# A change to a kernel

A Trainium2 kernel in raw Bass. Each change is traced through the code before it is run; then its result is given, and at the end why.

## The inputs

The reference program's inputs, by name, type and shape:

~~~text
L0_attn_x: float32 [4, 512, 128]
L0_attn_w_qkv: float32 [128, 384]
L0_attn_w_proj: float32 [128, 128]
L0_ffn_Wg: float32 [8, 128, 128]
L0_ffn_Wu: float32 [8, 128, 128]
L0_ffn_Wd: float32 [8, 128, 128]
L0_ffn_Wr: float32 [128, 8]
L0_ffn_temperature: float32 [1]
L1_attn_Wq: float32 [128, 128]
L1_attn_bq: float32 [128]
L1_attn_Wk: float32 [128, 128]
L1_attn_bk: float32 [128]
L1_attn_Wv: float32 [128, 128]
L1_attn_bv: float32 [128]
L1_attn_Wo: float32 [128, 128]
L1_attn_bo: float32 [128]
L1_ffn_router_w: float32 [32, 128]
L1_ffn_router_bias: float32 [32]
L1_ffn_gate_w: float32 [32, 128, 128]
L1_ffn_up_w: float32 [32, 128, 128]
L1_ffn_down_w: float32 [32, 128, 128]
L1_ffn_sgate_w: float32 [512, 128]
L1_ffn_sup_w: float32 [512, 128]
L1_ffn_sdown_w: float32 [128, 512]
~~~

## The kernel

This version passes the check below. Parts that the changes do not touch are left out, as marked.

~~~python
import math
from contextlib import ExitStack
import numpy as np
import concourse.bass as bass
from concourse import mybir
F32 = mybir.dt.float32
F32R = mybir.dt.float32r
U32 = mybir.dt.uint32
I32 = mybir.dt.int32
ALU = mybir.AluOpType
ACT = mybir.ActivationFunctionType
AX = mybir.AxisListType.X
P = 128
class Signal:
    def __init__(self, sem, step=1):
        self.sem, self.step, self.base = sem, step, 0
        self.inc = sem, step
# ... lines 18 to 21 left out
def build(nc, a, out):
    B, S, D = a["x"].shape
    T = B * S
    NT = T // P
    TB = S // P
    GW = 4 * P
    NG = T // GW
    PE, DVE, SCL, POOL, SP = nc.tensor, nc.vector, nc.scalar, nc.gpsimd, nc.sync
    with ExitStack() as ctx:
        def sb(name, shape, dt=F32, scope=ctx):
            return scope.enter_context(nc.sbuf_tensor(name, shape, dt))
        def signal(name, step=1):
            return Signal(ctx.enter_context(nc.semaphore(name)), step)
        banks = ctx.enter_context(nc.psum_tensor("banks", [P, 8, 512], F32))
        bank = [banks[:, n, :] for n in range(8)]
# ... lines 37 to 39 left out
        xn = rows_x[:, :, 0:D]
        xnT = sb("xnT", [P, T])
        ident = sb("ident", [P, P])
# ... lines 43 to 47 left out
        ones, before = sb("ones", [P, P]), sb("before", [P, P])
# ... lines 49 to 79 left out
        bq1, bk1, bv1 = (load_small(n, [D, 1], a[n].rearrange("(d o) -> d o", o=1)) for n in ("bq", "bk", "bv"))
        bo1 = load_small("bo", [P, D], a["bo"].rearrange("(o d) -> o d", o=1).broadcast_to([P, D]))
        smalls = small_loaded(n_small[0])
        def constants():
            POOL.memset(ident[:, :], 0.0).then_inc(*pool_const.inc)
# ... lines 85 to 88 left out
            POOL.memset(ones[:, :], 1.0).then_inc(*pool_const.inc)
# ... lines 90 to 143 left out
        def keep_busy(n, b):
            for _ in range(n):
                PE.matmul(b[:, 0:3 * D], ident[:, :], wqkv[:, :], start=True, stop=True)
        def keep_warm(n, b):
            for _ in range(n):
                PE.matmul(b[:, 0:P], ident[:, :], ident[:, :], start=True, stop=True)
# ... lines 150 to 157 stand in the diff
                for t in ts:
                    last = DVE.bn_stats(out=stats[:, t, :], in_=x[:, t, :])
                DV(last)
                for t in ts:
                    last = DVE.bn_aggr(out=mv[:, t, :], in_=stats[:, t, :])
                DV(last)
                DVE.tensor_scalar(rstd[:, 4 * g:4 * g + 4], mv[:, 4 * g:4 * g + 4, 1], 1e-5, None, ALU.add).then_inc(*var_ready.inc)
            def power(self, g):
                r = rstd[:, 4 * g:4 * g + 4]
                POOL.wait_ge(*var_ready(self.order[g] + 1))
                POOL.tensor_tensor(r, r, mhalf[:, 4 * g:4 * g + 4], ALU.pow).then_inc(*rstd_ready.inc)
            def normalise(self, g):
                DVE.wait_ge(*rstd_ready(self.order[g] + 1))
                if self.first:
                    DVE.wait_ge(*norms[self.first // NG - 1].transposed(g))
                for t in range(4 * g, 4 * g + 4):
# ... lines 174 to 181 stand in the diff
                    last = PE.transpose(bank[6][:, t * P:(t + 1) * P], xn[:, 4 * g + t, :], ident[:, :])
                last.then_inc(*xT_transposed.inc)
            def copy(self, g):
# ... lines 185 to 194 stand in the diff
                self.w = sb(f"w{name}", [P, 3, P], F32, scope)
                self.high, self.low = (sb(f"w_{n}{name}", [P, 2, P], F32R, scope) for n in ("high", "low"))
        kept = [Expert(f"{n}") for n in range(4)]
        sg = [sb(f"sg{p}", [P, GW]) for p in range(2)]
        hT = [sb(f"hT{p}", [P, GW]) for p in range(2)]
# ... lines 200 to 204 left out
        gate_done, up_done, down_done = signal("gate_done"), signal("up_done"), signal("down_done")
        silu_done, hidden_done, added = signal("silu_done"), signal("hidden_done"), signal("added")
# ... lines 207 to 214 left out
        class FFN0:
# ... lines 216 to 218 left out
            def logits(g, norm):
                PE.wait_ge(*norm.ready(g))
# ... lines 221 to 226 left out
            def scalar_route(n):
# ... lines 228 to 230 left out
                SCL.activation(z, z, ACT.Tanh, scale=0.5).then_inc(*route_exp_done.inc)
                SCL.wait_ge(*route_exp_done(3 * n + 1))
                SCL.activation(fb, z, ACT.Abs, scale=0.5, bias=off_center[:, 0:1]).then_inc(*route_exp_done.inc)
                SCL.wait_ge(*route_exp_done(3 * n + 2))
                SCL.activation(fb, fb, ACT.Tanh, scale=-1.0 / 0.6).then_inc(*route_exp_done.inc)
# ... lines 236 to 282 left out
        NE, TOPK, SHARED = 32, 4, 4
# ... lines 284 to 296 left out
        def clear_sorted_rows(chunks):
            for c in chunks:
                SP.dma_start(sorted_rows[c * 16 * P:(c + 1) * 16 * P, :].rearrange("(p r) w -> p r w", r=16),
                             zeros[:, :].unsqueeze(1).broadcast_to([P, 16, ROW])).then_inc(*zeroed.inc)
# ... lines 301 to 323 left out
        shared_added, combined = signal("shared_added"), signal("combined")
# ... lines 325 to 333 left out
        class Sorted:
            def __init__(self, name, scope, norm, splits, steps, ins, outs, following, output=None):
                def own_sb(n, shape, dt=F32):
                    return sb(f"{n}_{name}", shape, dt, scope)
                self.own_sb, self.scope, self.norm, self.following, self.output = own_sb, scope, norm, following, output
                self.splits, self.first, self.steps, self.ins, self.outs = splits, steps, steps + 4 * SHARED, ins, outs
                self.now = steps + 2 * SHARED
                self.so_far = own_sb("so_far", [P, NG + 1, NE])
                self.place, self.row_of = own_sb("place", [P, 4 * TOPK]), own_sb("row_of", [P, NG, 4 * TOPK], U32)
                self.taken, self.sums, self.start = own_sb("taken", [P, 2 * NE]), own_sb("sums", [P, 3, 2 * NE]), own_sb("start", [P, 3, NE])
                self.column, self.tiles_of, self.taken_row = own_sb("column", [32, 16]), own_sb("tiles_of", [32, 3, 32]), own_sb("taken_row", [P, NE])
                self.spread32 = product[0:32, :, :].rearrange("p t e -> p (t e)")[:, 0:4 * P].rearrange("p (c j) -> p c j", j=P)
                self.chosen = own_sb("chosen", [P, NE])
                self.within, self.opened = own_sb("within", [P, 2, 3, NE]), own_sb("opened", [P, 2, 3, NE])
                self.found, self.facts = own_sb("found", [P, 2, 3, 3, NE]), own_sb("facts", [P, 2, 4])
                self.power, self.whole = own_sb("power", [P, 4, TOPK]), own_sb("whole", [P, 4, TOPK])
                self.table = own_sb("table", [1, 2, 2, PAIRS_OF_TILES], I32)
                self.expert_at, self.spare_at, self.valid = (own_sb(n, [P, PAIRS_OF_TILES]) for n in ("expert_at", "spare_at", "valid"))
# ... lines 352 to 356 left out
            def scalar_split(self, g):
                cols = slice(g * GW, (g + 1) * GW)
                SCL.wait_ge(*up_done(self.first // NG * (g + 1)))
                SCL.wait_ge(*self.norm.ready(g))
                SCL.copy(x_high[:, cols], xnT[:, cols]).then_inc(*x_high_ready.inc)
# ... lines 362 to 374 stand in the diff
                ts, ids = range(4 * g, 4 * g + 4), slice(4 * g, 4 * g + 4)
                self.norm.statistics(g, updated[g])
                yield "variance"
                self.norm.normalise(g)
                yield "normalised"
                power, whole = self.power[:, :, :], self.whole[:, :, :]
# ... lines 381 to 385 left out
                DVE.tensor_tensor(power, top[:, ids, 0:TOPK], top[:, ids, 0:1].broadcast_to([P, 4, TOPK]), ALU.subtract).then_inc(*route_exp_in.inc)
# ... lines 387 to 425 left out
            def vector_low(self, g):
                cols = slice(g * GW, (g + 1) * GW)
                DVE.wait_ge(*x_high_ready(self.splits + g + 1))
                DVE.tensor_tensor(x_low[:, cols], xnT[:, cols], x_high[:, cols], ALU.subtract).then_inc(*sorted_low_ready.inc)
            def tensor_logits(self, g):
# ... lines 431 to 434 left out
                PE.wait_ge(*self.norm.ready(g))
# ... lines 436 to 455 left out
            def vector_first_table(self):
# ... lines 457 to 467 left out
                DVE.tensor_tensor(spread32[:, 1:3, :], ones[0:32, :].unsqueeze(1).broadcast_to([32, 2, P]),
                                  column[:, 2:4].unsqueeze(2).broadcast_to([32, 2, P]), ALU.mult).then_inc(*tiles_ready.inc)
# ... lines 470 to 503 left out
            def vector_facts(self, ps, facts_of_tile, V):
# ... lines 505 to 511 left out
                own = own2[:, :].unsqueeze(2).unsqueeze(3).broadcast_to([P, 2, V, NE])
# ... lines 513 to 527 left out
            def vector_diagonal(self, pairs):
                DVE.tensor_tensor(self.diagonal(pairs), ident[:, 0:pairs].unsqueeze(1).unsqueeze(1).broadcast_to([P, 2, 3, pairs]),
                                  self.facts[:, :, 0:3].unsqueeze(3).broadcast_to([P, 2, 3, pairs]), ALU.mult).then_inc(*spread_ready.inc)
# ... lines 531 to 539 left out
            def tensor_spread(self, ps, nth, pairs):
# ... lines 541 to 543 left out
                PE.matmul(ps[64:P, 0:3 * pairs], ones[:, 0:64], of_tile[:, 1, :], start=True, stop=True).then_inc(*spread_mm.inc)
# ... lines 545 to 551 left out
            def tensor_first_table(self):
# ... lines 553 to 555 left out
                PE.matmul(ps[0:32, 1:2], self.so_far[:, NG - 1, :], ones[:, 0:1], start=True, stop=True).then_inc(*count_mm.inc)
# ... lines 557 to 562 left out
            def tensor_rest_table(self):
# ... lines 564 to 566 left out
                PE.matmul(ps[0:32, 1:2], self.taken_row[0:1, :], ones[0:1, 0:1], start=True, stop=True).then_inc(*count_mm.inc)
# ... lines 568 to 570 left out
                PE.matmul(ps[:, 6 * NE:7 * NE], self.spread32[:, 0, :], ident[0:32, 0:32], start=True, stop=True).then_inc(*upto_mm.inc)
# ... lines 572 to 574 left out
            def scalar_shared(self, s):
                SCL.wait_ge(*gate_done(s + 1))
                if s > 1:
                    SCL.wait_ge(*hidden_done(s - 1))
                SCL.activation(sg[s % 2][:, :], bank[s % 2][:, :], ACT.Silu).then_inc(*silu_done.inc)
            def vector_shared(self, s):
                DVE.wait_ge(*silu_done(s + 1))
                DVE.wait_ge(*up_done(s + 1))
                if s > 1:
                    DVE.wait_ge(*down_done(s - 1))
                DVE.tensor_tensor(hT[s % 2][:, :], sg[s % 2][:, :], bank[2 + s % 2][:, :], ALU.mult).then_inc(*hidden_done.inc)
            def vector_shared_add(self, g):
                xg = x[:, 4 * g:4 * g + 4, :]
                DVE.wait_ge(*down_done(self.first + 4 * g + 4))
                DVE.scalar_tensor_tensor(out=xg, in0=bank[4 + g % 2][:, :].rearrange("p (j d) -> p j d", d=D), scalar=0.5,
                                         in1=xg, op0=ALU.mult, op1=ALU.add).then_inc(*shared_added.inc)
            def tensor_gate_up(self, s, experts, fresh=None):
                g, e = divmod(s - self.first, SHARED)
                q, cols = s % 2, slice(g * GW, (g + 1) * GW)
                if s > 1:
                    PE.wait_ge(*silu_done(s - 1))
# ... lines 596 to 600 left out
                if s > 1:
                    PE.wait_ge(*hidden_done(s - 1))
                product3(bank[2 + q][:, :], experts[e], 1, cols).then_inc(*up_done.inc)
            def tensor_down(self, s, experts):
                g, e = divmod(s - self.first, SHARED)
                PE.wait_ge(*hidden_done(s + 1))
                if e == 0 and g > 1:
                    PE.wait_ge(*shared_added(g - 1))
                elif e == 0 and self.first:
                    PE.wait_ge(*scaled_done(self.first - 1 + g))
                if e == 0 and g == 1:
                    PE.wait_ge(*table_ready(1))
                for j in range(4):
                    last = PE.matmul(bank[4 + g % 2][:, j * P:(j + 1) * P], hT[s % 2][:, j * P:(j + 1) * P], experts[e].w[:, 2, :],
                                     start=e == j == 0, stop=e == j == SHARED - 1, skip_group_check=True)
                last.then_inc(*down_done.inc)
            def tiles(self, room):
# ... lines 618 to 626 left out
                back = [home.rearrange("p (t n d) -> p t n d", n=TOPK, d=D)
                        for home in (xnT[:, :], r_home[:, :, :, :].rearrange("p a t e -> p (a t e)"),
                                     routed.scratch[:, 0:TOPK * GW] if self.following else
                                     rows_x[:, :, :].rearrange("p t r -> p (t r)")[:, 0:TOPK * GW],
                                     routed.scratch[:, TOPK * GW:2 * TOPK * GW])]
                late = range(self.now, self.steps)
                self.pair = {g: routed.scratch[:, (44 + 4 * g) * P:(48 + 4 * g) * P].rearrange("p (t d) -> p t d", d=D) for g in (2, 3)}
# ... lines 634 to 640 stand in the diff
                def quad(signal_of_quad, q):
                    return signal_of_quad(q + 1)
# ... lines 643 to 645 left out
                def sync_engine():
# ... lines 647 to 688 left out
                    if self.output is None:
                        load_back(2)
                    load_back(3)
                    if self.output is not None:
# ... lines 693 to 700 stand in the diff
                            POOL.indirect_dma_start(expert_rows, bass.IndirectOffsetOnAxis(goal[:, 4 * q + i:4 * q + i + 1], 0),
                                                    y[q % 6][:, i * P:(i + 1) * P], None).then_inc(*returned[q % 6].inc)
                def scalar_engine():
# ... lines 704 to 718 left out
                    def silu(q):
                        SCL.wait_ge(*quad(pair_mm, q))
                        if q == 0:
                            SCL.wait_ge(*hidden_done(self.now))
# ... lines 723 to 725 left out
                    def evict_hT(q):
                        SCL.wait_ge(*quad(hrT_mm, q))
                        if q == 0:
                            SCL.wait_ge(*down_done(self.now))
                        if q > 1:
                            SCL.wait_ge(*quad(rows_mm, q - 2))
                        SCL.copy(hT[q % 2][:, :], bank[6][:, :]).then_inc(*hrT_ready.inc)
# ... lines 733 to 753 left out
                    for n in range(QUADS):
# ... lines 755 to 760 left out
                        if self.following and SPLIT_AT <= n < SPLIT_AT + SHARED:
                            SCL.wait_ge(*expert_loaded[0](8))
                            expert_kept = kept[n - SPLIT_AT]
# ... lines 764 to 771 stand in the diff
                        if q > 1:
                            DVE.wait_ge(*quad(pair_mm, q - 2))
                        DVE.tensor_copy(t[q % 2][:, :], bank[q % 2][:, :]).then_inc(*t_ready.inc)
                    def goals(q):
                        rows, js = tile[q % 3], slice(4 * q, 4 * q + 4)
                        DVE.wait_ge(*loaded(q))
                        DV(DVE.tensor_tensor(match[:, :, :], rows[:, :, SLOT], self.expert_at[:, js].unsqueeze(2).broadcast_to([P, 4, TOPK]), ALU.is_equal))
# ... lines 779 to 790 left out
                    def weighted_y(q):
# ... lines 792 to 795 left out
                        DVE.tensor_tensor(y[q % 6][:, :].rearrange("p (i d) -> p i d", d=P), bank[7][:, :].rearrange("p (i d) -> p i d", d=P),
                                          part[q % 3][:, :, 1].unsqueeze(2).broadcast_to([P, 4, P]), ALU.mult).then_inc(*rows_out_ready.inc)
# ... lines 798 to 800 left out
                    for n in range(QUADS):
                        hidden(n)
                        if n == 0:
                            next(self.rest_of_vector)
# ... lines 805 to 808 left out
                        if n + 1 < QUADS:
                            goals(n + 1)
# ... lines 811 to 837 stand in the diff
                    def transposes(q):
                        PE.wait_ge(*loaded(q))
                        for i in range(4):
                            last = PE.transpose(bank[q % 2][:, i * P:(i + 1) * P], tile[q % 3][:, i, 0:D], ident[:, :])
                        last.then_inc(*tT_mm.inc)
# ... lines 843 to 877 left out
                    for n in range(QUADS):
# ... lines 879 to 881 left out
                        elif n:
                            PE.wait_ge(*shared_added(2))
# ... lines 884 to 898 left out
                    down_rows(QUADS - 1)
                    self.tensor_gate_up(late[0], kept, 8 if self.following else None)
# ... lines 901 to 909 stand in the diff
                vector_engine()
                tensor_engine()
                for s in (mask_ready, rank_mm, rows_ready, shared_added, combined, sorted_low_ready):
# ... lines 913 to 929 left out
            def store(self, g):
                SP.wait_ge(*self.combined[g])
                SP.dma_start(self.output[:, 4 * g:4 * g + 4, :], x[:, 4 * g:4 * g + 4, :]).then_inc(*stored.inc)
            def pool_pair(self, g):
# ... lines 934 to 945 stand in the diff
                    DV(last)
# ... lines 947 to 960 stand in the diff
            for s in (gate_done, up_done, down_done, silu_done, hidden_done):
                s.ends(steps)
# ... lines 963 to 971 left out
        def high_part(expert, i):
            SCL.wait_ge(*expert_loaded[i // 4](4))
            SCL.copy(expert.high[:, :, :], expert.w[:, 0:2, :]).then_inc(*w_high_ready.inc)
        def low_part(expert, i, engine=POOL):
            engine.wait_ge(*w_high_ready(i + 1))
            engine.tensor_tensor(expert.low[:, :, :], expert.w[:, 0:2, :], expert.high[:, :, :], ALU.subtract).then_inc(*w_low_ready.inc)
        def ffn0(updated, outer, norm, srt=None, following=None):
# ... lines 979 to 986 left out
            steps = STEPS + (4 * SHARED if srt else 0)
            now = srt.now if srt else STEPS
# ... lines 989 to 1005 left out
            def add(engine, s):
                g = s // rows
                xg = x[:, 4 * g:4 * g + 4, :]
# ... lines 1009 to 1011 left out
                engine.tensor_tensor(xg, ys[s % 2][:, :].rearrange("p (j d) -> p j d", d=D), xg, ALU.add).then_inc(*added.inc)
# ... lines 1013 to 1024 left out
            def pool_engine():
                def low(g):
                    cols = slice(g * GW, (g + 1) * GW)
                    POOL.wait_ge(*x_high_ready(g + 1))
                    POOL.tensor_tensor(x_low[:, cols], xnT[:, cols], x_high[:, cols], ALU.subtract).then_inc(*x_low_ready.inc)
# ... lines 1030 to 1057 left out
            def scalar_engine():
# ... lines 1059 to 1061 left out
                SCL.wait_ge(*norm.ready(0))
                SCL.copy(x_high[:, 0:GW], xnT[:, 0:GW]).then_inc(*x_high_ready.inc)
# ... lines 1064 to 1071 left out
                def scale(s):
# ... lines 1073 to 1075 left out
                    SCL.wait_ge(*down_done(s + 1))
# ... lines 1077 to 1181 left out
            def tensor_engine():
                def gate_up(s):
# ... lines 1184 to 1187 left out
                    if s > 1:
                        PE.wait_ge(*silu_done(s - 1))
# ... lines 1190 to 1194 left out
                    if s > 1:
                        PE.wait_ge(*hidden_done(s - 1))
                    product3(bank[2 + q][:, :], experts[e], 1, cols).then_inc(*up_done.inc)
                def down(s):
# ... lines 1199 to 1203 left out
                    PE.wait_ge(*hidden_done(s + 1))
# ... lines 1205 to 1207 left out
                    last.then_inc(*down_done.inc)
# ... lines 1209 to 1253 left out
            stage_ends(2 * NG if srt else NG, steps, (8, 4) if srt else (4, 4), 3 + (NG if srt else 0), 9 + (NG if srt else 0))
# ... lines 1255 to 1258 left out
            return summed
        H, HD, M = 16, 8, 64
# ... lines 1261 to 1267 stand in the diff
            def own(name, shape):
                return sb(name, shape, F32, scope)
            in_high, in_low, in_down = (parts_of(flat) for flat in (
                routed.scratch[:, :], routed.w[:, 0:20, :].rearrange("p e c -> p (e c)"), routed.w[:, 20:NE, :].rearrange("p e c -> p (e c)")))
            qT, kT = r_home[:, :, :, :].rearrange("p a t e -> p (a t e)"), in_high(T)
            v_sb = in_high(NT, D)
            klm, qlm = in_low(B, M), in_low(B, M)
            QB = in_high(B, H * M)
# ... lines 1276 to 1303 left out
            late = parts_of(QB[:, :, :].rearrange("p b c -> p (b c)"))
# ... lines 1305 to 1341 left out
            def turn(signal_of_turn, n, b):
# ... lines 1343 to 1368 left out
            def pool_engine():
                norm.power(NG - 1)
                attn0_constants()
                for b in range(B):
                    cols = slice(b * S, (b + 1) * S)
                    POOL.wait_ge(*q_ready(b + 1))
                    PO(POOL.tensor_copy(x_high[:, cols], qT[:, cols]))
                    POOL.tensor_tensor(x_low[:, cols], qT[:, cols], x_high[:, cols], ALU.subtract).then_inc(*q_split.inc)
# ... lines 1377 to 1411 left out
            def scalar_engine():
# ... lines 1413 to 1421 left out
                def exp3(i):
                    b, k, _ = item(i)
# ... lines 1424 to 1495 left out
            def vector_engine():
# ... lines 1497 to 1535 left out
                def max3(i):
                    b, k, _ = item(i)
# ... lines 1538 to 1603 left out
                for n in range(6):
                    for b in range(B):
                        DVE.wait_ge(*turn(AA_mm, n + 1, b))
# ... lines 1607 to 1610 left out
                    for b in range(B):
                        DVE.wait_ge(*turn(QQ_mm, n + 1, b))
                        if n < 5:
                            DVE.wait_ge(*turn(part_ready, n + 1, b))
                            combine(A[b][:, :, 0:M], product(b)[:, :, 0:M], -0.25, A_part[b][:, :, :], ALU.add)
                        DVE.wait_ge(*turn(Q_ready, n + 1, b))
                        combine(y[b], y_part[b][:, :, :], 2.75, product(b)[:, :, M:TC],
                                ALU.add).then_inc(*next_ready.inc)
                        DVE.wait_ge(*turn(next_ready, n + 1, b))
# ... lines 1620 to 1639 left out
                def residual(b):
                    xb = x[:, b * TB:(b + 1) * TB, :]
                    DVE.wait_ge(*pr_mm(b + 1))
# ... lines 1643 to 1648 stand in the diff
                        for i in halves:
                            maxima(i)
# ... lines 1651 to 1656 left out
            def tensor_engine():
                PE.wait_ge(*smalls)
                for b in range(B):
                    cols = slice(b * S, (b + 1) * S)
                    bq, bk, bv = (bank[3 * (b % 2) + n] for n in range(3))
                    PE.wait_ge(*norm.ready(b))
# ... lines 1663 to 1667 left out
                    if b > 1:
                        PE.wait_ge(*q_ready(b - 1))
                        PE.wait_ge(*k_ready(b - 1))
                        PE.wait_ge(*v_ready(b - 1))
                    PE.matmul(bq[:, :], wqkv[:, 0:D], xnT[:, cols], start=True, stop=True).then_inc(*q_mm.inc)
                    PE.matmul(bk[:, :], wqkv[:, D:2 * D], xnT[:, cols], start=True, stop=True).then_inc(*k_mm.inc)
# ... lines 1674 to 1678 left out
                PE.wait_ge(*q_ready(B))
# ... lines 1680 to 1757 left out
                def scores1(i):
                    b, t, h = i // 8, i // 2 % 4, i % 2
                    if i < 2:
                        PE.wait_ge(*turn(next_ready, 6, 0))
# ... lines 1762 to 1784 left out
                def landmark_values(b):
                    PE.wait_ge(*turn(next_ready, 6, max(b, 2)))
# ... lines 1787 to 1792 left out
                def turn_maxima(b, half):
# ... lines 1794 to 1796 left out
                    else:
                        PE.wait_ge(*turn(next_ready, 6, 3))
# ... lines 1799 to 1810 left out
                def values1(b, c):
                    PE.wait_ge(*e1_ready(NK * b + 4 * c + 4))
                    if b and c == 0:
                        PE.wait_ge(*values_out(b))
                        PE.wait_ge(*res_done(b))
# ... lines 1816 to 1830 left out
                def output(b):
                    PE.wait_ge(*svT_ready(b + 1))
                    for j in range(TB):
                        last = PE.matmul(bank[2][:, j * P:(j + 1) * P], svT[b % 2][:, j * P:(j + 1) * P], wproj[:, :], start=True, stop=True)
                    last.then_inc(*pr_mm.inc)
# ... lines 1836 to 1896 left out
        def attn1(earlier, outer, norm, srt):
            inner = outer.enter_context(ExitStack())
            def own(name, shape):
                return sb(name, shape, F32, inner)
            NW = 2 * S // P - 1
            HALVES = [range(0, NW, 2), range(1, NW, 2)]
            WA = len(HALVES[0])
# ... lines 1904 to 1915 stand in the diff
            steps = 4 * SHARED
            LATE = dict(normalised=1, transposes=2, copy=2, logits=3, split=3, scores=3, top=4, hot=4, counted=4, exp=4, rank=5,
                        weights=5, rows=5, low=6)
            FIRST_TABLE = (0, 1, 2)
# ... lines 1920 to 1937 stand in the diff
                def evict_v(b, parts=(0, 1)):
                    for h, n in ((0, 4), (1, NW - 4)):
# ... lines 1940 to 1942 left out
                        SCL.copy(vw[b % 2][:, 4 * h * D:(4 * h + n) * D], bank[2 + h][:, 0:n * P]).then_inc(*v_ready.inc)
# ... lines 1944 to 1952 left out
                def evict(b, h):
# ... lines 1954 to 1956 left out
                    SCL.copy(EwT[h][:, :, :].rearrange("p w q -> p (w q)"), bank[2 + h][:, 0:len(HALVES[h]) * P]).then_inc(*ewT_ready.inc)
                def averages(b):
                    bo, o = bank[4 + b % 2], oT[b % 2]
                    SCL.wait_ge(*ov_mm(2 * b + 2))
                    if b > 1:
                        SCL.wait_ge(*res_done(b - 1))
                    SCL.activation(o[:, 0:64], bo[:, 0:64], ACT.Identity, bias=bv1[:, 0:1])
                    SCL.activation(o[:, 64:S - 64], bo[:, 64:S - 64], ACT.Identity, bias=bv1[:, 0:1], scale=0.5)
                    SCL.activation(o[:, S - 64:S], bo[:, S - 64:S], ACT.Identity, bias=bv1[:, 0:1]).then_inc(*oT_ready.inc)
                SCL.wait_ge(*bias_ready(1))
# ... lines 1967 to 1970 left out
                for b in range(B):
                    if b:
                        srt.norm.copy(b - 1)
                    exp(b, 0)
                    exp(b, 1)
                    if b == 0:
                        evict_v(0, (1,))
# ... lines 1978 to 1990 stand in the diff
                        evict_v(b + 1)
                for s in range(now):
                    srt.scalar_shared(s)
                    if s == LATE["copy"]:
                        srt.norm.copy(LAST)
                    if s == LATE["split"]:
                        srt.scalar_split(LAST)
# ... lines 1998 to 2006 stand in the diff
                    DVE.tensor_reduce(out=mw[:, b, WA * h:WA * h + k], in_=bank[h][:, 0:k * P].rearrange("p (w c) -> p w c", c=P),
                                      axis=AX, op=ALU.max, negate=True).then_inc(*mw_ready.inc)
                def scale(b, h):
# ... lines 2010 to 2013 left out
                    DVE.tensor_tensor(Ew[h][:, :, :], Ew[h][:, :, :], total.unsqueeze(2).broadcast_to([P, k, P]), ALU.mult).then_inc(*ew_scaled.inc)
                def residual(b):
                    xs = x[:, b * TB:(b + 1) * TB, :]
                    DVE.wait_ge(*po_mm(b + 1))
                    DVE.tensor_tensor(xs, bank[6][:, :].rearrange("p (j d) -> p j d", d=D), xs, ALU.add).then_inc(*res_done.inc)
                pieces = [srt.vector_group(b, done) for b in range(B)]
# ... lines 2020 to 2033 stand in the diff
                            scale(b, 0)
                            scale(b, 1)
                        for piece in ("hot", "counted", "weights", "rows"):
                            routed_piece(b - 1, piece)
# ... lines 2038 to 2058 stand in the diff
                    if g and e == 0:
                        srt.vector_shared_add(g - 1)
                    for piece in Sorted.VECTOR[1:]:
                        if s == LATE[piece]:
                            routed_piece(LAST, piece)
# ... lines 2064 to 2070 left out
            def tensor_engine():
                PE.wait_ge(*smalls)
                def columns(b):
                    return xnT[:, b * S:(b + 1) * S]
                def project_q(b):
                    PE.wait_ge(*norm.ready(b))
                    if b:
                        PE.wait_ge(*ew_ready(2 * b - 1))
                    PE.matmul(bank[0][:, :], wq1[:, :], columns(b), start=True, stop=True).then_inc(*q_mm.inc)
# ... lines 2080 to 2093 left out
                def scores(b, h):
                    PE.wait_ge(*q_ready(b + 1))
# ... lines 2096 to 2106 left out
                def values(b, h):
# ... lines 2108 to 2110 left out
                        PE.wait_ge(*oT_ready(b - 1))
                    for k, w in enumerate(HALVES[h]):
# ... lines 2113 to 2156 stand in the diff
                        project_k(b + 1)
                        project_v(b + 1)
                srt.tensor_gate_up(0, kept)
                for s in range(now):
                    if s < now - 1:
                        srt.tensor_gate_up(s + 1, kept)
# ... lines 2163 to 2230 left out
~~~

## The check

Each version is built for the chip and then run in the instruction-level simulator with its race detector on. The run must end, and the outputs must be finite and agree with the reference within bounds. A version can fail by a data race, a semaphore race, a deadlock, NaN or inf, wrong values, a read of memory that it has not written, or a refusal by the build. The simulator fills memory that was never written with NaN and refuses most reads of bytes that still belong to an earlier tile.

## Change 1, to the kernel above

~~~diff
--- before.py
+++ after.py
@@ -150,8 +150,8 @@
         var_ready, rstd_ready, xn_ready = signal("var_ready"), signal("rstd_ready"), signal("xn_ready")
         xT_transposed, xT_ready = signal("xT_transposed"), signal("xT_ready")
         class Norm:
-            def __init__(self, first, turn=None, order=None):
-                self.first, self.turn, self.order = first, turn or range(first, first + NG), order or range(first, first + NG)
+            def __init__(self, first, order=None):
+                self.first, self.order = first, order or range(first, first + NG)
             def statistics(self, g, ready):
                 ts = range(4 * g, 4 * g + 4)
                 DVE.wait_ge(*ready)
@@ -174,8 +174,8 @@
                     last = DVE.tensor_scalar(xn[:, t, :], x[:, t, :], mv[:, t, 0:1], rstd[:, t:t + 1], ALU.subtract, ALU.mult)
                 last.then_inc(*xn_ready.inc)
             def transposes(self, g, meanwhile=0):
-                if self.turn[g]:
-                    PE.wait_ge(*xT_ready(self.turn[g]))
+                if self.order[g]:
+                    PE.wait_ge(*xT_ready(self.order[g]))
                 keep_busy(meanwhile, bank[6])
                 PE.wait_ge(*xn_ready(self.order[g] + 1))
                 for t in range(4):
@@ -185,10 +185,10 @@
                 SCL.wait_ge(*self.transposed(g))
                 SCL.copy(xnT[:, g * GW:(g + 1) * GW], bank[6][:, :]).then_inc(*xT_ready.inc)
             def transposed(self, g):
-                return xT_transposed(self.turn[g] + 1)
+                return xT_transposed(self.order[g] + 1)
             def ready(self, g):
-                return xT_ready(self.turn[g] + 1)
-        norms = [Norm(NG * n) for n in range(4)] + [Norm(16, (16, 17, 19, 21), (16, 17, 19, 20)), Norm(20, (18, 20, 22, 23), (18, 21, 22, 23))]
+                return xT_ready(self.order[g] + 1)
+        norms = [Norm(NG * n) for n in range(4)] + [Norm(16, (16, 17, 19, 21)), Norm(20, (18, 20, 22, 23))]
         x_high, x_low = sb("x_high", [P, T], F32R), sb("x_low", [P, T], F32R)
         class Expert:
             def __init__(self, name, scope=ctx):
@@ -362,13 +362,13 @@
             def scalar_exp(self, g):
                 SCL.wait_ge(*route_exp_in(self.ins + g + 1))
                 SCL.activation(self.power[:, :, :], self.power[:, :, :], ACT.Tanh, scale=0.5).then_inc(*route_exp_done.inc)
-            def pool_dispatch(self, g, power_after, other_after=None, other_norm=None):
+            def pool_dispatch(self, g, power_after, other_after=(), other_norm=None):
                 POOL.wait_ge(*rows_ready(g + 1))
                 for i in range(4 * TOPK):
-                    if i == other_after:
-                        other_norm.power(NG - 1)
                     if i == power_after and g < NG - 1:
                         self.norm.power(g + 1)
+                    if i in other_after:
+                        other_norm.power(2 + other_after.index(i))
                     POOL.indirect_dma_start(sorted_rows, bass.IndirectOffsetOnAxis(self.row_of[:, g, i:i + 1], 0),
                                             rows_x[:, 4 * g + i // TOPK, :], None).then_inc(*dispatched_of[g].inc)
             def vector_group(self, g, updated):
@@ -634,7 +634,7 @@
                 self.shared = [shared_added(g + 1) for g in range(NG)]
                 self.back, self.back_here = back, [s(1) for s in back_loaded]
                 self.paired, self.combined = {g: pair_added(g - 1) for g in (2, 3)}, [combined(g + 1) for g in range(NG)]
-                NORM_AT, TURN_AT = (16, 17), (4, 6)
+                NORM_AT, TURN_AT = 19, 5
                 def pairs(q):
                     b = 2 + 2 * (q % 2)
                     return banks[:, b:b + 2, :].rearrange("p b (i c) -> p (b i) c", c=2 * P)
@@ -693,8 +693,8 @@
                         self.store(2)
                 def pool_engine():
                     for q in range(QUADS):
-                        if self.following and q in NORM_AT:
-                            self.following.power(NORM_AT.index(q))
+                        if self.following and q == NORM_AT:
+                            self.following.power(0)
                         POOL.wait_ge(*goal_ready(q + 1))
                         POOL.wait_ge(*quad(rows_out_ready, q))
                         for i in range(4):
@@ -764,8 +764,8 @@
                             SCL.copy(expert_kept.high[:, :, :], expert_kept.w[:, 0:2, :]).then_inc(*w_high_ready.inc)
                     for s in late:
                         self.scalar_shared(s)
-                        if self.following and s - self.now in TURN_AT:
-                            self.following.copy(TURN_AT.index(s - self.now))
+                        if self.following and s - self.now == TURN_AT + 1:
+                            self.following.copy(0)
                 def vector_engine():
                     def evict_t(q):
                         DVE.wait_ge(*quad(tT_mm, q))
@@ -811,27 +811,37 @@
                         if self.following and SPLIT_AT < n <= SPLIT_AT + SHARED:
                             low_part(kept[n - SPLIT_AT - 1], 7 + n - SPLIT_AT, DVE)
                     weighted_y(QUADS - 1)
-                    self.vector_sum(0)
                     if self.following:
-                        self.following.statistics(0, self.combined[0])
-                    for s in late:
-                        self.vector_shared(s)
-                        g, e = divmod(s - self.first, SHARED)
-                        if s == self.now:
-                            self.vector_sum(1)
-                        if self.following and s == self.now + 1:
-                            self.following.statistics(1, self.combined[1])
-                        if self.following and s == self.now + 3:
-                            self.following.normalise(0)
-                        if self.following and s == self.now + 5:
-                            self.following.normalise(1)
-                        if g == 3 and e == 0:
-                            self.vector_shared_add(2)
-                        if self.output is not None and g == 3 and e == 1:
-                            self.vector_sum(2)
-                    if self.output is not None:
+                        second_sum = self.vector_sums(1)
+                        for s in late:
+                            self.vector_shared(s)
+                            if s == self.now:
+                                self.vector_sum(0)
+                            elif s == self.now + 1:
+                                self.following.statistics(0, self.combined[0])
+                            elif s == self.now + 2:
+                                next(second_sum)
+                            elif s == self.now + 3:
+                                next(second_sum)
+                            elif s == self.now + 4:
+                                self.following.normalise(0)
+                            elif s == self.now + 5:
+                                self.following.statistics(1, self.combined[1])
+                            elif s == self.now + 6:
+                                self.vector_shared_add(2)
+                    else:
+                        self.vector_sum(0)
+                        for s in late:
+                            self.vector_shared(s)
+                            g, e = divmod(s - self.first, SHARED)
+                            if s == self.now:
+                                self.vector_sum(1)
+                            if g == 3 and e == 0:
+                                self.vector_shared_add(2)
+                            if g == 3 and e == 1:
+                                self.vector_sum(2)
                         self.vector_sum(3, shared_next=True)
-                    self.vector_shared_add(3)
+                        self.vector_shared_add(3)
                 def tensor_engine():
                     PE.wait_ge(*table_ready(1))
                     PE.wait_ge(*routed.loaded(8))
@@ -901,9 +911,10 @@
                     for s in late:
                         if s + 1 in late:
                             self.tensor_gate_up(s + 1, kept, 8 if self.following and s + 1 < self.now + SHARED else None)
-                        if self.following and s - self.now in TURN_AT:
-                            self.following.transposes(TURN_AT.index(s - self.now))
-                        self.tensor_down(s, kept)
+                        if self.following and s - self.now == TURN_AT:
+                            self.following.transposes(0)
+                        if not self.following or s + 2 < self.steps:
+                            self.tensor_down(s, kept)
                 sync_engine()
                 pool_engine()
                 scalar_engine()
@@ -934,12 +945,16 @@
                 POOL.wait_ge(*self.back_here[g])
                 POOL.tensor_tensor(self.pair[g], self.back[g][:, :, 2, :], self.back[g][:, :, 3, :], ALU.add).then_inc(*pair_added.inc)
             def vector_sum(self, g, shared_next=False):
+                for _ in self.vector_sums(g, shared_next):
+                    pass
+            def vector_sums(self, g, shared_next=False):
                 xg, b = x[:, 4 * g:4 * g + 4, :], self.back[g]
                 DVE.wait_ge(*self.back_here[g])
                 if not shared_next:
                     DVE.wait_ge(*self.shared[g])
                 half = routed.scratch[:, (36 + 8 * (g % 2)) * P:(44 + 8 * (g % 2)) * P].rearrange("p (t n d) -> p t n d", n=2, d=D)
                 DV(DVE.tensor_tensor(half, b[:, :, 0:2, :], b[:, :, 2:4, :], ALU.add))
+                yield
                 DV(DVE.tensor_tensor(xg, half[:, :, 0, :], xg, ALU.add))
                 last = DVE.tensor_tensor(xg, half[:, :, 1, :], xg, ALU.add)
                 if shared_next:
@@ -947,14 +962,18 @@
                     self.combined[g] = self.shared[g]
                 else:
                     last.then_inc(*combined.inc)
+                yield
             def vector_combine(self, g):
                 xg, b = x[:, 4 * g:4 * g + 4, :], self.back[g]
                 DVE.wait_ge(*self.back_here[g])
                 DVE.wait_ge(*self.shared[g])
                 DV(DVE.tensor_tensor(xg, b[:, :, 0, :], xg, ALU.add))
+                yield
                 DV(DVE.tensor_tensor(xg, b[:, :, 1, :], xg, ALU.add))
+                yield
                 DVE.wait_ge(*self.paired[g])
                 DVE.tensor_tensor(xg, self.pair[g], xg, ALU.add).then_inc(*combined.inc)
+                yield
         def stage_ends(splits, steps, loaded, ins, outs):
             for s in (x_high_ready, logits_done):
                 s.ends(splits)
@@ -1261,7 +1280,7 @@
         NK = H // 2
         R = S // M
         HALF = [slice(0, 64), slice(64, P)]
-        res_done = signal("res_done")
+        res_done, bias_ready = signal("res_done"), signal("bias_ready")
         q_mm, k_mm, v_mm = signal("q_mm"), signal("k_mm"), signal("v_mm")
         q_ready, k_ready, v_ready = signal("q_ready"), signal("k_ready"), signal("v_ready")
         def attn0(updated, scope, norm):
@@ -1643,6 +1662,8 @@
                     DVE.tensor_tensor(xb, bank[2][:, :].rearrange("p (j d) -> p j d", d=D), xb, ALU.add).then_inc(*res_done.inc)
                 for i in range(2, 8):
                     maxima(i)
+                DVE.tensor_scalar(bo1[:, :], bo1[:, :], ident[:, 0:1], None, ALU.mult)
+                DVE.tensor_scalar(bq1[:, :], bq1[:, :], 1.0 / math.sqrt(8.0), None, ALU.mult).then_inc(*bias_ready.inc)
                 evict_w()
                 for b in range(B + 1):
                     for piece, halves in enumerate(AHEAD[b]):
@@ -1904,12 +1925,10 @@
             SC = 1.0 / math.sqrt(8.0)
             Ew, EwT = ([own(f"{n}{h}", [P, len(HALVES[h]), P]) for h in range(2)] for n in ("Ew", "EwT"))
             mw, sw = own("mw", [P, B, NW]), own("sw", [P, B, NW])
-            bqs, bo_row = own("bqs", [P, 1]), own("bo_row", [P, D])
             oT, qT, kT = zip(*([own(f"{n}{p}", [P, S]) for n in ("oT", "qT1", "kT1")] for p in range(2)))
             vw1 = own("vw1", [P, (NW + 1) * D])
-            own("returns", [P, 7 * P])
+            own("returns", [P, 8 * P])
             vw = [own("vw0", [P, (NW + 1) * D]), vw1]
-            bias_ready = signal("bias_ready")
             sc_mm, mw_ready, ew_ready, ew_scaled = (signal(n) for n in ("sc_mm", "mw_ready", "ew_ready", "ew_scaled"))
             ewT_mm, ewT_ready, ov_mm, oT_ready, po_mm = (signal(n) for n in ("ewT_mm", "ewT_ready", "ov_mm", "oT_ready", "po_mm"))
             done = [res_done(b + 1) for b in range(B)]
@@ -1920,18 +1939,18 @@
             now = srt.now
             LAST = B - 1
             def pool_engine():
+                norm.power(1)
                 earlier.pool_pair(2)
                 srt.norm.power(0)
-                norm.power(2)
                 earlier.pool_pair(3)
-                srt.pool_dispatch(0, 6, 4, norm)
+                srt.pool_dispatch(0, 8, (3, 9), norm)
                 srt.pool_dispatch(1, 1)
                 srt.pool_dispatch(2, 1)
                 srt.pool_dispatch(3, 0)
             def scalar_engine():
                 def evict_q(b):
                     SCL.wait_ge(*q_mm(b + 1))
-                    SCL.activation(qT[b % 2][:, :], bank[0][:, :], ACT.Identity, bias=bqs[:, 0:1], scale=SC).then_inc(*q_ready.inc)
+                    SCL.activation(qT[b % 2][:, :], bank[0][:, :], ACT.Identity, bias=bq1[:, 0:1], scale=SC).then_inc(*q_ready.inc)
                 def evict_k(b):
                     SCL.wait_ge(*k_mm(b + 1))
                     SCL.activation(kT[b % 2][:, :], bank[1][:, :], ACT.Identity, bias=bk1[:, 0:1]).then_inc(*k_ready.inc)
@@ -1978,13 +1997,17 @@
                     if b:
                         srt.scalar_exp(b - 1)
                         srt.scalar_split(b - 1)
-                        if b < LAST:
-                            norm.copy(b + 1)
+                        if b == 2:
+                            norm.copy(3)
                     evict(b, 0)
                     evict(b, 1)
+                    if b == 0:
+                        norm.copy(1)
                     averages(b)
                     if b == 0:
                         SCL.wait_ge(*earlier.back_here[2])
+                    if b == 1:
+                        norm.copy(2)
                     if b < LAST:
                         evict_q(b + 1)
                         evict_k(b + 1)
@@ -1998,9 +2021,6 @@
                     if s == LATE["exp"]:
                         srt.scalar_exp(LAST)
             def vector_engine():
-                DVE.wait_ge(*smalls)
-                DVE.tensor_scalar(bo_row[:, :], bo1[:, :], ident[:, 0:1], None, ALU.mult)
-                DVE.tensor_scalar(bqs[:, :], bq1[:, :], SC, None, ALU.mult).then_inc(*bias_ready.inc)
                 def maximum(b, h):
                     k = len(HALVES[h])
                     DVE.wait_ge(*sc_mm(2 * b + h + 1))
@@ -2020,14 +2040,26 @@
                 tables, srt.rest_of_vector = srt.vector_first_table(), srt.vector_rest_table()
                 def routed_piece(b, piece):
                     assert next(pieces[b]) == piece
+                def last_shared_add():
+                    xg = x[:, 3 * TB:4 * TB, :]
+                    DVE.wait_ge(*down_done(0))
+                    DVE.scalar_tensor_tensor(out=xg, in0=bank[5][:, :].rearrange("p (j d) -> p j d", d=D), scalar=0.5,
+                                             in1=xg, op0=ALU.mult, op1=ALU.add).then_inc(*shared_added.inc)
+                third, fourth = earlier.vector_combine(2), earlier.vector_combine(3)
+                norm.normalise(1)
                 maximum(0, 0)
                 maximum(0, 1)
                 scale(0, 0)
                 scale(0, 1)
+                last_shared_add()
                 for b in range(B):
                     if b:
                         maximum(b, 0)
                         maximum(b, 1)
+                        if b == 1:
+                            next(third)
+                        elif b == 2:
+                            norm.normalise(3)
                         for piece in ("scores", "top"):
                             routed_piece(b - 1, piece)
                         if b > 1:
@@ -2038,21 +2070,23 @@
                         if b == 1:
                             scale(b, 0)
                             scale(b, 1)
-                            earlier.vector_combine(3)
-                            norm.statistics(3, earlier.combined[3])
+                            next(third)
+                            norm.statistics(2, earlier.combined[2])
+                            for _ in fourth:
+                                pass
+                            norm.normalise(2)
                     residual(b)
                     routed_piece(b, "variance")
-                    if b:
+                    if b == 0:
+                        next(third)
+                    elif b == 1:
+                        norm.statistics(3, earlier.combined[3])
+                    if b > 1:
                         srt.vector_low(b - 1)
-                    if b == 0:
-                        earlier.vector_combine(2)
-                    elif b == 1:
-                        norm.normalise(3)
                     if b < LAST:
                         routed_piece(b, "normalised")
-                    if b == 0:
-                        norm.statistics(2, earlier.combined[2])
-                        norm.normalise(2)
+                    if b == 1:
+                        srt.vector_low(0)
                 for s in range(now):
                     srt.vector_shared(s)
                     g, e = divmod(s, SHARED)
@@ -2113,44 +2147,63 @@
                         last = PE.matmul(bo[:, w * 64:w * 64 + P], vw[b % 2][:, w * D:(w + 1) * D], EwT[h][:, k, :],
                                          start=(h == k == 0), stop=(h == 1 and k == NW - WA - 1), skip_group_check=True)
                     last.then_inc(*ov_mm.inc)
+                bank6_free = (norm.ready(1), srt.norm.ready(0), norm.ready(3), srt.norm.ready(2))
                 def output(b):
                     if b == 0:
                         PE.wait_ge(*bias_ready(1))
-                    PE.wait_ge(*(norm.ready(b + 1) if b + 1 < B else srt.norm.ready(b - 1)))
-                    PE.matmul(bank[6][:, :], ones[:, :], bo_row[:, :].unsqueeze(1).broadcast_to([P, TB, D]), start=True, stop=False,
+                    PE.wait_ge(*bank6_free[b])
+                    PE.matmul(bank[6][:, :], ones[:, :], bo1[:, :].unsqueeze(1).broadcast_to([P, TB, D]), start=True, stop=False,
                               skip_group_check=True)
                     PE.wait_ge(*oT_ready(b + 1))
                     for j in range(TB):
                         last = PE.matmul(bank[6][:, j * P:(j + 1) * P], oT[b % 2][:, j * P:(j + 1) * P], wo1[:, :], start=False,
                                          stop=j == TB - 1, skip_group_check=True)
                     last.then_inc(*po_mm.inc)
+                def last_shared_down(e):
+                    PE.wait_ge(*hidden_done(e + 1 - SHARED))
+                    for j in range(4):
+                        last = PE.matmul(bank[5][:, j * P:(j + 1) * P], hT[e % 2][:, j * P:(j + 1) * P], kept[e].w[:, 2, :],
+                                         start=False, stop=e == j == SHARED - 1, skip_group_check=True)
+                    last.then_inc(*down_done.inc)
                 tables, srt.rest_of_tensor = srt.tensor_first_table(), srt.tensor_rest_table()
+                PE.wait_ge(*silu_done(-1))
                 project_q(0)
+                PE.wait_ge(*silu_done(0))
                 project_k(0)
+                PE.wait_ge(*hidden_done(-1))
                 project_v(0, (0,))
                 for b in range(B):
                     scores(b, 0)
                     scores(b, 1)
                     if b == 0:
+                        norm.transposes(1)
+                        PE.wait_ge(*hidden_done(0))
                         project_v(0, (1,))
-                        keep_busy(2, bank[5])
+                        last_shared_down(2)
+                        last_shared_down(3)
                     else:
                         srt.norm.transposes(b - 1)
                         srt.tensor_logits(b - 1)
-                        if b < LAST:
-                            norm.transposes(b + 1)
+                        if b == 2:
+                            norm.transposes(3)
                         keep_busy(2, bank[5 - b % 2])
                     if b == 1:
                         srt.tensor_rank(0)
+                        PE.wait_ge(*earlier.shared[3])
                     turned(b, 0)
                     turned(b, 1)
                     values(b, 0)
                     values(b, 1)
                     if b > 1:
                         srt.tensor_rank(b - 1)
-                    if 0 < b < LAST:
-                        project_q(b + 1)
-                    output(b)
+                    if b == 1:
+                        output(1)
+                        norm.transposes(2)
+                        project_q(2)
+                    else:
+                        if 0 < b < LAST:
+                            project_q(b + 1)
+                        output(b)
                     if b == 0:
                         project_q(1)
                     if b < LAST:
~~~

### Trace

1. Hunks in order.
 - `Norm`: `turn` dropped, so `order` indexes var, rstd, xn and xT; norms[4] is (16,17,19,21), norms[5] is (18,20,22,23).
 - `pool_dispatch`: tuple `other_after`, powers `2 + index`.
 - `tiles`: `NORM_AT=19`, `TURN_AT=5`. Only group 0 is normed there; the last two `tensor_down` calls are skipped when following.
 - `vector_sums` and `vector_combine` become generators.
 - `bias_ready` moves out; `bo1` and `bq1` are scaled in place in attn0.
 - attn1: `bqs` and `bo_row` go, `returns` grows to 8*P. The Pool, Scalar, Vector and Tensor orders change, with banks 0 to 3, 5 and 6 involved.

2. Do the four engines agree on the new norm order?
 - Pool: power(0) is 16, `norm.power(1)` 17, `srt.norm.power(0)` 18. In `pool_dispatch(0, 8, (3, 9), norm)`, i=3 gives 19, i=8 gives 20, i=9 gives 21. The next dispatches give 22 and 23.
 - Tensor: 16 in the late steps, 17 at b=0, 18 at b=1, 19 after `output(1)`, 20 and 21 at b=2, 22 at b=3, 23 late.
 - Scalar copies: 16, copy(1)=17, srt 0=18, copy(2)=19, srt 1=20, copy(3)=21, then 22 and 23.
 - Vector statistics: 16, 17, then variance(0)=18, statistics(2)=19, variance(1)=20, statistics(3)=21.
 - Vector normalises: 16, 17, 18 (b=0), 19 (b=1), 20, 21 (b=2).
 All agree.

3. Can Pool block at `q == NORM_AT`? `self.following.power(0)` waits var_ready(17), from `statistics(0, ...)` at now+1, after `vector_sum(0)` and its wait on `back_here[0]`. If that load needed quad 19, Pool would wait for itself. `FIRST_TABLE` and the separate rest table suggest that group 0 does not depend on the last quads. The loads' own waits are left out (lines 647 to 688), so no fault is claimed here. The late loop then runs: now+4 normalise(0), PE transposes(0) at now+5 before its down, scalar copy at now+6. No cycle appears.

4. Do the postponed downs count correctly? For `s + 2 < self.steps`, steps now+6 and now+7 are skipped. `last_shared_down(2)` waits `hidden_done(-1)`, which after `s.ends(steps)` is step now+6; `last_shared_down(3)` waits hidden_done(0). They read hT[0] and hT[1], the parities of those steps. They accumulate into bank 5 with `start=False` after e=0 and e=1 of group 3; `keep_busy(2, bank[5])` at b=0 is gone, so nothing printed clears bank 5 in between. `last_shared_add` waits down_done(0). `PE.wait_ge(*earlier.shared[3])` precedes values(1), the next writer of bank 5. At b=1 `keep_busy` uses bank 4, after output(0) waited oT_ready(1).

5. Are banks 0 to 3 free for attn1? `silu_done(-1)` frees bank 0 for project_q(0), `silu_done(0)` bank 1, `hidden_done(-1)` bank 2, and `hidden_done(0)` bank 3 before `project_v(0, (1,))`. These match `sg[s % 2]` from `bank[s % 2]` and `bank[2 + s % 2]`.

6. Do the scaled biases lose their load wait? `DVE.wait_ge(*smalls)` is removed. In attn0 PE waits `smalls` first, and Vector has already waited on `AA_mm` and `QQ_mm` from PE by the time the two `tensor_scalar` calls run, so the load is ordered before them. `ident` was used by PE transposes that Vector depends on. `output(0)` and the scalar start both wait bias_ready(1).

7. Space: `bqs` (4 bytes) and `bo_row` (512 bytes) go, `returns` gains 512 bytes. The total does not grow. What `returns` must cover in the earlier stage's layout is left out.

8. Bank 6 is shared by transposes, `output` and `residual`. Walk b=0. transposes(1) writes it and copy(1) empties it; output(0) waits `norm.ready(1)`. residual(0) waits po_mm(1) and reads it. The next writer, srt.transposes(0), waits xn_ready(19). The 19th xn increment is `routed_piece(0, "normalised")`, which stands after residual(0) in the Vector queue. The reuse is ordered.

9. Walk b=1. srt.transposes(0) writes bank 6, copy 18 empties it, and output(1) waits `srt.norm.ready(0)`, which is xT_ready(19). It writes bank 6 and increments po_mm to 2. The very next PE calls are `norm.transposes(2)`:
 - `if self.order[g]: PE.wait_ge(*xT_ready(self.order[g]))` with order 19 waits xT_ready(19), already met before output(1).
 - `keep_busy(meanwhile, bank[6])` with 0 emits nothing.
 - `PE.wait_ge(*xn_ready(self.order[g] + 1))` waits xn_ready(20).
 - It then writes `bank[6][:, t * P:(t + 1) * P]` for t = 0 to 3, the whole bank.
 Does xn_ready(20) imply that residual(1) has read bank 6? The 20th increment is `norm.normalise(2)`. In the Vector code it stands inside `if b == 1:`, after `for _ in fourth: pass`, and the following statement is `residual(b)`. So the increment comes before residual(1), not after it as in step 8.

10. Could another wait close this? `output` and `transposes` are printed whole, and neither waits on `res_done(2)`. residual(1) waits `po_mm(b + 1)`, which orders it after output(1), but nothing orders it before the transposes. The Trainium skill's PSUM page states that a TensorE write and a VectorE access on one bank and quadrant at once raise a collision, so nothing in hardware arbitrates it. The Vector read and the four transposes together each cover all 128 partitions and all 512 columns. The Vector read of `bank[6][:, :]` and the PE writes are unordered on every schedule. If the PE wins, x receives transposed xn in place of the projection.

11. Of the remaining bank 6 turns: srt.transposes(1) at b=2 waits xn_ready(21), given by `routed_piece(1, "normalised")` after residual(1), so that is sound. norm.transposes(3) follows it, waits xT_ready(21), and its data is copied before output(2), which waits norm.ready(3). srt.transposes(2) waits xn_ready(23), after residual(2). Only the b=1 turn is open.

12. Weighing: no build refusal or cycle was found in printed lines; the unseen load waits and layout remain minor doubts. The certain fault is the unordered pair on bank 6, `norm.transposes(2)` after `output(1)` against `residual(1)`. The forecast is that the race detector reports a PSUM race there first, ahead of any wrong values.

Verdict before the run: it fails with a data race (chance of passing: 5 in 100).

### Result

The version failed with a data race.

~~~text
PsumBankConflict: PSUM bank conflict (core 0): DVE READ(banks) and the earlier PE WRITE(banks) both use PSUM bank 6, partitions 0-31, and nothing orders them: the earlier instruction is PE instruction #3222 and engine DVE is only synchronized with PE instructions through #3218.
Prior Instruction I-12676 :  PE Matmult out=[dt.float32@banks_set+3456:[[4096, 128], [1, 128]]] in=[dt.float32@ident_set:[[128, 128], [1, 128]], dt.float32@rows_x_set+1540:[[2240, 128], [1, 128]]] start_tensor_calc=True stop_tensor_calc=True is_transpose=True tile_size=(128, 128) tile_position=(0, 0)  update:S[xT_transposed]++1
Current Instruction I-12197 : DVE TensorTensor wait:S[po_mm]>=2 out=[dt.float32@x_set+512:[[2048, 128], [1, 512]]] in=[dt.float32@banks_set+3072:[[4096, 128], [1, 512]], dt.float32@x_set+512:[[2048, 128], [1, 512]]] op=AluOpType.add  update:S[res_done]++1
~~~

## Trying a fix

Steps 9 and 10 found it: PE #3222 is a transpose of `norm.transposes(2)`, ordered behind `output(1)` only, while DVE I-12197, `residual(1)` at `po_mm` 2, reads bank 6 synchronized through PE #3218. PE must await `res_done(2)`.

~~~diff
--- before.py
+++ after.py
@@ -2199,4 +2199,5 @@
                     if b == 1:
                         output(1)
+                        PE.wait_ge(*res_done(2))
                         norm.transposes(2)
                         project_q(2)
~~~

The second `res_done` increment sits on the read of bank 6, so the transposes now follow it. No cycle appears: `residual(1)` needs `po_mm(2)`, issued before the wait, and `averages(1)` precedes `norm.copy(2)` on Scalar. The bank 6 turns at b=2 and b=3 are covered by an xn count after the previous residual. No count or space changes. The remaining risk is a second fault in the large reordering, in left-out layout or load waits. Chance of passing: 77 in 100.

The patched version passed the check.

The pass confirms that the added wait leaves no reported race or deadlock; the patched version was not run on a chip. It cures the fault and keeps the change's order. The word "only" in the try leaves out the wait on `xn_ready(20)`, which also held the transposes back, but its increment comes before `residual(1)`. `project_q(2)`, which does not touch bank 6, now also stands behind `residual(1)`. "PE must await `res_done(2)`" is too strong: placing `norm.normalise(2)` after `residual(b)` at b=1 would also order the pair, though no run tested that.

## Why change 1 failed

The rule, from the message and the Trainium skill's PSUM page, is that two engines on one bank and quadrant must be ordered. Before the change, `norm.transposes(b + 1)` ran ahead of `output(b)`, and the next bank 6 writer waited for a normalise issued after the residual.

A chip could be harmed too (not run): by that page an overlap raises `PSUM_COLLISION` and corrupts reads, and a transpose that lands first replaces the projection.

The trace in hindsight. Steps 8 to 10 decided it, and they hold: step 8 found the increment that protects b=0, and steps 9 and 10 found none at b=1. Step 3 rested partly on left-out load waits and on what `FIRST_TABLE` "suggest[s]"; step 7 left the layout that `returns` must cover open. The patched version keeps both of those places unchanged, so its pass settles them for the simulator. Step 11's claim that only the b=1 turn is open agrees with the run, since the one added wait stands at that turn.

To carry over. When a write to a PSUM bank is moved, check that it is ordered, directly or through other waits, after the bank's last access by another engine. The increment that it rests on may be that access's own or one ordered after it, but not one issued earlier on that engine's queue.
